# A change to a kernel

A Trainium2 kernel in raw Bass. Each change is traced through the code before it is run; then its result is given, and at the end why.

## The inputs

From the reference program:

~~~python
kernel_name = 'mk_audio_tower_d1_tok_audfeat256_r4_f00f58'
~~~

The reference program's inputs, by name, type and shape:

~~~text
x: float32 [8, 4, 750]
L0_tok_W1: float32 [64, 4]
L0_tok_b1: float32 [64]
L0_tok_W2: float32 [64, 64]
L0_tok_b2: float32 [64]
L0_tok_W3: float32 [64, 4]
L0_tok_b3: float32 [64]
L0_tok_W4: float32 [64, 64]
L0_tok_b4: float32 [64]
L0_attn_wqv_w: float32 [1536, 64]
L0_attn_wqv_b: float32 [1536]
L0_attn_wk: float32 [8, 64]
L0_attn_fanin_w: float32 [64, 64]
L0_attn_fanin_b: float32 [64]
L0_ffn_Wg: float32 [8, 64]
L0_ffn_bg: float32 [8]
L0_ffn_W1: float32 [8, 256, 64]
L0_ffn_b1: float32 [8, 256]
L0_ffn_W2: float32 [8, 64, 256]
L0_ffn_b2: float32 [8, 64]
~~~

## The kernel

This version passes the check below. Parts that the changes do not touch are left out, as marked.

~~~python
import concourse.bass as bass
from concourse import mybir
from contextlib import ExitStack
F32 = mybir.dt.float32
BF16 = mybir.dt.bfloat16
ALU = mybir.AluOpType
ACT = mybir.ActivationFunctionType
AX = mybir.AxisListType
B, DIMS, L, D = 8, 4, 750, 64
TOK = B * L
ROUNDS = 8
HALF = L // 2
CH = 125
NC = TOK // CH
NH = 8
HP = NH // 2
NE, HID = 8, 256
EPS = 1e-5
HALF_NH = NH // 2
QUADS = 8
QUARTER = HALF - HALF // 2
NT = -(-QUARTER // QUADS)
LQUADS = QUARTER - QUADS * (NT - 1)
PART = D // 2
COLS = 2 * QUARTER
GROUP = 8
NG = NT // GROUP
HBLK = -(-HALF // 32)
HPAD = 32 * HBLK
NBLK = 2 * HBLK
LBLK = HALF - 32 * (HBLK - 1)
RING = 5
ACT_NUM, ACT_DEN = 7, 16
WIN = 32 + QUADS - 1
TINY = 2.0 ** -60
TC = B * HALF
EC = 500
NQC = TC // EC
NCC = TC // CH
SUB = EC // CH
NLOADS = 1 + 4 + 16 + 8 * HALF_NH + 4 * HALF_NH
NPARTS = 1 + 2 * HALF_NH
NQS, NVS = HALF_NH, 3
VCH = 120
NVC = TC // VCH
PRODUCTS = ((0, 0), (0, 1), (1, 0), (1, 1), (0, 2), (2, 0))
LOW = -3.0e38
def reversed_half(buf, b):
    a = buf[64:128, b, L - 1:L]
    return bass.AP(a.tensor, a.offset, [list(a.ap[0]), [-HALF, 2], [-1, HALF]])
def on_scalar(i, part):
    k = 2 * i + part
    return (k + 1) * ACT_NUM // ACT_DEN > k * ACT_NUM // ACT_DEN
def quads(t):
    return LQUADS if t == NT - 1 else QUADS
def merged(t):
    return True
def steps(t):
    one = [(0, 2)] if merged(t) else [(0, 0), (0, 1)]
    return one + [(i, part) for i in range(1, quads(t)) for part in range(2)]
def scalar_step(i, part):
    return part < 2 and on_scalar(i, part)
def first_step(t):
    return sum(len(steps(u)) for u in range(t))
def made_before(t, k, scalar):
    return sum(scalar_step(*step) == scalar for u in range(t) for step in steps(u)) \
        + sum(scalar_step(*step) == scalar for step in steps(t)[:k])
STEPS = first_step(NT)
TURN = -(-STEPS // RING) * RING
class Attention:
    def __init__(self, ctx, sbuf, semaphore):
        self.qx = [sbuf(ctx, f"qx{k}", [128, 2, HALF_NH, L]) for k in range(2)]
        self.xs = [sbuf(ctx, f"xs{k}", [128, 2, 2, QUARTER]) for k in range(2)]
        self.ksum = sbuf(ctx, "ksum", [128, L], BF16)
        self.vb = [sbuf(ctx, f"vb{k}", [128, NT, D]) for k in range(2)]
        self.vf = [sbuf(ctx, f"vf{k}", [128, NBLK, D]) for k in range(2)]
        self.ex = [sbuf(ctx, f"ex{k}", [128, 32 * NBLK]) for k in range(2)]
        self.ext = [sbuf(ctx, f"ext{k}", [128, NBLK, 4, GROUP, QUADS]) for k in range(2)]
        self.pair_in = [semaphore(ctx, f"pair_in{k}") for k in range(2)]
        self.xs_stored = semaphore(ctx, "xs_stored")
        self.h_stored = semaphore(ctx, "h_stored")
        self.ks_stored = semaphore(ctx, "ks_stored")
        self.q_stored = [semaphore(ctx, f"q_stored{k}") for k in range(NQS)]
        self.v_stored = [semaphore(ctx, f"v_stored{k}") for k in range(NVS)]
    def flat_ext(self, k, lo, hi):
        return self.ext[k][lo:hi, :, :, :, :].rearrange("p k h t r -> p (k h t r)")
    def load_part(self, part, queue, n, b, g, scratch_x, scratch_qk, scratch_ks, scratch_v):
        into = self.pair_in[g]
        if part == 0:
            queue.dma_start(self.ksum[0:6 * HALF_NH, :], scratch_ks[6 * HALF_NH * g:6 * HALF_NH * (g + 1),
                                                                    bass.ds(b * L, L)]).then_inc(into, 16)
            for h in range(2):
                for a in range(2):
                    p0 = 32 * (2 * h + a)
                    queue.dma_start(self.xs[g][p0:p0 + 32, 0, :, 0:QUARTER - a],
                                    scratch_x[64 * h:64 * h + 64, bass.ds(b, 1), QUARTER * a:QUARTER * a + QUARTER - a]
                                    .rearrange("(k w) o c -> w k (o c)", k=2)).then_inc(into, 16)
            for part_w in range(2):
                for dup in range(4):
                    for k in range(2):
                        row = 64 * k + PART * part_w
                        queue.dma_start(self.qx[g][32 * dup:32 * dup + 32, part_w, k:HALF_NH:2, :],
                                        scratch_qk[bass.ds(n * 2, 2), row:row + PART, :]
                                        .rearrange("o p c -> p o c")).then_inc(into, 16)
        elif part <= HALF_NH:
            j = part - 1
            head = HALF_NH * g + j
            cols = slice(NH * D + head * D, NH * D + head * D + D)
            for h in range(2):
                for a in range(2):
                    row = b * HALF + h * TC + QUARTER * a
                    p0 = 32 * j + QUADS * (2 * h + a)
                    queue.dma_start(self.vb[g][p0:p0 + QUADS, 0:NT - 1, :],
                                    scratch_v[bass.ds(row, QUADS * (NT - 1)), cols]
                                    .rearrange("(t p) d -> p t d", p=QUADS)).then_inc(into, 16)
                    queue.dma_start(self.vb[g][p0:p0 + LQUADS - a, NT - 1, :],
                                    scratch_v[bass.ds(row + QUADS * (NT - 1), LQUADS - a), cols]).then_inc(into, 16)
        else:
            j = part - 1 - HALF_NH
            head = HALF_NH * g + j
            cols = slice(head * D, head * D + D)
            for h in range(2):
                row = b * HALF + h * TC
                queue.dma_start(self.vf[g][32 * j:32 * j + 32, h * HBLK:(h + 1) * HBLK - 1, :],
                                scratch_v[bass.ds(row, 32 * (HBLK - 1)), cols]
                                .rearrange("(t p) d -> p t d", p=32)).then_inc(into, 16)
                queue.dma_start(self.vf[g][32 * j:32 * j + LBLK, (h + 1) * HBLK - 1, :],
                                scratch_v[bass.ds(row + 32 * (HBLK - 1), LBLK), cols]).then_inc(into, 16)
def build(nc, A, out):
    scratch_qk = nc.dram_tensor("scratch_qk", (B * HP, 128, L), F32, kind="Internal").ap()
    scratch_h = nc.dram_tensor("scratch_h", (128, TC), F32, kind="Internal").ap()
    scratch_ks = nc.dram_tensor("scratch_ks", (2 * NH * 3, TOK), BF16, kind="Internal").ap()
    scratch_x = nc.dram_tensor("scratch_x", (128, B, HALF), F32, kind="Internal").ap()
    scratch_v = nc.dram_tensor("scratch_v", (TOK, 2 * NH * D), F32, kind="Internal").ap()
    whole = ExitStack()
    with whole:
        def sbuf(ctx, name, shape, dt=F32):
            return ctx.enter_context(nc.sbuf_tensor(name, shape, dt))
        def psum(ctx, name, shape):
            return ctx.enter_context(nc.psum_tensor(name, shape, F32))
        def semaphore(ctx, name):
            return ctx.enter_context(nc.semaphore(name))
# ... lines 143 to 151 left out
def phase_tokens(nc, A, sbuf, psum, semaphore, at, oacc, window, ratio, select, scratch_h, scratch_x, scratch_qk, scratch_ks, scratch_v):
    with ExitStack() as ctx:
# ... lines 154 to 167 left out
        wka = sbuf(ctx, "wka", [128, 2 * NH])
        wks = sbuf(ctx, "wks", [128, HP])
        wkr = sbuf(ctx, "wkr", [128, HP])
        wqr = sbuf(ctx, "wqr", [128, HP, 2, D])
        signs = sbuf(ctx, "signs", [128, HP, 2, 2 * NH])
        weights = semaphore(ctx, "weights")
        signs_made = semaphore(ctx, "signs_made")
        with ExitStack() as inner:
            x10 = sbuf(inner, "x10", [128, B // 2, HALF])
            x7 = at.flat_ext(0, 0, 7)[:, 0:TOK]
            state = sbuf(inner, "state", [128, B, L + 2])
            last = at.flat_ext(1, 0, 128)[:, 0:B * (L + 2)].rearrange("p (b l) -> p b l", b=B)
            ps = [psum(inner, f"ps{k}", [128, 2, 512]) for k in range(4)]
            loaded = semaphore(inner, "loaded")
            zeroed = semaphore(inner, "zeroed")
            cleared = semaphore(inner, "cleared")
            summed = semaphore(inner, "summed")
            kept_act = semaphore(inner, "kept_act")
            kept_vec = semaphore(inner, "kept_vec")
            mixed = semaphore(inner, "mixed")
            h_act = semaphore(inner, "h_act")
            h_vec = semaphore(inner, "h_vec")
            chain = semaphore(inner, "chain_a")
            NLOAD = 6
            NWB = 9
            with nc.Block() as block:
                @block.sync
                def _(sp):
# ... lines 196 to 199 left out
                    sp.dma_start(w3b[:, :], A["w3b"]).then_inc(loaded, 16)
                    sp.dma_start(x7[:, :], A["x7"]).then_inc(loaded, 16)
                    sp.dma_start(w32[:, :], A["wqv"]).then_inc(weights, 16)
                    sp.dma_start(wkc[:, :], A["wkc"]).then_inc(weights, 16)
# ... lines 204 to 212 left out
                def _(pool):
                    pool.memset(state[:, :, 0:1], 0.0).then_inc(zeroed, 1)
                    pool.memset(last[:, :, 1:2], 0.0).then_inc(zeroed, 1)
                    pool.memset(last[:, :, L:L + 1], 0.0).then_inc(zeroed, 1)
                    pool.memset(signs[:, :, :, :], 0.0).then_inc(cleared, 1)
                    pool.memset(window[:, :, :, :], 0.0).then_inc(cleared, 1)
                @block.tensor
                def _(pe):
                    pe.wait_ge(loaded, 16 * NLOAD)
                    pe.wait_ge(zeroed, 3)
                    def into(b, h, lo=0, hi=128):
                        return ps[b % 4][lo:hi, h, 0:HALF]
                    def from_input(t, p):
                        if t or p >= 2:
                            pe.wait_ge(kept_act, t * 4 + p - 1)
                            pe.wait_ge(kept_vec, t * 4 + p - 1)
                        for b in (2 * p, 2 * p + 1):
                            for h in range(2):
                                lo = 32 * (2 * (b % 2) + h)
                                mm = pe.matmul(into(b, h), w1b[lo:lo + 10, (t + 1) % 2 * (b % 2), :],
                                               x10[lo:lo + 10, p, :], start=True, stop=(t == 0))
                            if t == 0:
                                mm.then_inc(summed, 1)
# ... lines 236 to 264 left out
                    for b in range(B):
# ... lines 266 to 268 left out
                        mm.then_inc(mixed, 1)
                def two(buf, lo, p0=0, p1=128):
                    return lambda b: buf[p0:p1, b, lo:lo + L].rearrange("p (h c) -> p h c", h=2)
                @block.scalar
# ... lines 273 to 290 left out
                def _(vec):
                    links = [0]
                    def link(ins):
                        links[0] += 1
                        ins.then_inc(chain, 1)
                        vec.wait_ge(chain, links[0])
# ... lines 297 to 320 left out
                    for a in range(2):
                        diag = signs[:, :, a, :]
                        for p in range(HP):
                            for k in range(4):
                                head, lo = 2 * p + k // 2, PART * k
                                at_k = 2 * HALF_NH * (head // HALF_NH) + HALF_NH * (k % 2) + head % HALF_NH
                                vec.tensor_copy(diag[lo:lo + PART, p, at_k:at_k + 1], wks[lo:lo + PART, p:p + 1])
                    for k in range(4):
                        vec.tensor_copy(window[32 * k:32 * k + 32, :, :, QUADS - 1 + QUADS * k],
                                        wka[32 * k:32 * k + 32, :].rearrange("p (a n) -> p a n", a=2))
                    link(vec.reciprocal(ratio[:, :], wka[:, NH:2 * NH]))
# ... lines 332 to 340 left out
        with ExitStack() as inner:
# ... lines 342 to 347 left out
            xt = oacc[:, 1:, :].rearrange("p b l -> p (b l)")
            hx = at.flat_ext(1, 0, 128)[:, 0:TC]
            h_made = semaphore(inner, "h_made")
            wqs = sbuf(inner, "wqs", [128, 2, 2 * NH])
            bqs = sbuf(inner, "bqs", [4 * NH, 1])
            ks32 = cen[0:4 * NH, :]
            kparts = [sq[0:4 * NH, k * TC // 2:(k + 1) * TC // 2].bitcast(BF16) for k in range(2)]
            kparts.append(cen[64:64 + 4 * NH, 0:TC // 2].bitcast(BF16))
            qs = [at.qx[1][:, 0, k, :] for k in range(NQS)]
            vs = [at.flat_ext(0, 0, VCH)[:, k * 2048:(k + 1) * 2048].rearrange("p (h c) -> p h c", h=2) for k in range(NVS)]
            pq = psum(inner, "pq", [128, 2, 512])
            pv = [psum(inner, f"pv{k}", [128, 2, 512]) for k in range(2)]
            px = psum(inner, "px", [128, 512])
            py = psum(inner, "py", [128, 512])
            mean_sum = semaphore(inner, "mean_sum")
            var_sum = semaphore(inner, "var_sum")
            cen_made = semaphore(inner, "cen_made")
            sq_made = semaphore(inner, "sq_made")
            std_made = semaphore(inner, "std_made")
            rstd_made = semaphore(inner, "rstd_made")
            spread_made = semaphore(inner, "spread_made")
            eps_set = semaphore(inner, "eps_set")
            x_made = semaphore(inner, "x_made")
            signed = semaphore(inner, "signed")
            signed_kept = semaphore(inner, "signed_kept")
            zero_set = semaphore(inner, "zero_set")
            ks_sum = semaphore(inner, "ks_sum")
            ks_kept = semaphore(inner, "ks_kept")
            part = semaphore(inner, "part")
            q_sum = semaphore(inner, "q_sum")
            q_made = semaphore(inner, "q_made")
            v_sum = semaphore(inner, "v_sum")
            v_made = semaphore(inner, "v_made")
            prepared = semaphore(inner, "prepared")
            xs_stored, ks_stored, q_stored, v_stored = at.xs_stored, at.ks_stored, at.q_stored, at.v_stored
            def on_act(c):
                return c % 6 == 5
            def cols(c):
                return slice(c * EC, (c + 1) * EC)
            def queries_of(k):
                c = (k * VCH + VCH - 1) // EC
                lo, hi = c * EC // HALF * HP, (c + 1) * EC // HALF * HP
                mine = [i for i in range(NVC) if (i * VCH + VCH - 1) // EC == c]
                at_k = k - mine[0]
                return range(lo + at_k * (hi - lo) // len(mine), lo + (at_k + 1) * (hi - lo) // len(mine))
            def bank(c):
                return (px, py)[c % 2]
            NSTEP = 3 * (NQC - 1)
            rows_v = scratch_v.rearrange("(h c p) d -> c p h d", h=2, p=VCH)
            rows_ks = scratch_ks.rearrange("(h k) (b a t) -> k a h b t", k=3, b=B, a=2)
            with nc.Block() as block:
                @block.sync
                def _(sp):
                    for c in range(NVC):
                        if not on_act(c):
                            sp.wait_ge(v_made, 2 * c + 2)
                            sp.dma_start(rows_v[c], vs[c % NVS]).then_inc(v_stored[c % NVS], 16)
                        if c == 11:
                            sp.wait_ge(x_made, NQC)
# ... lines 407 to 418 left out
                def _(pe):
                    def mean(c):
                        if c:
                            pe.wait_ge(x_made, c)
                        pe.matmul(px[:, 0:EC], avg[:, :], ht[:, cols(c)], start=True, stop=True).then_inc(mean_sum, 1)
                    def var(c):
                        pe.wait_ge(sq_made, c + 1)
                        for k in range(SUB):
                            cc = c * SUB + k
                            mm = pe.matmul(py[0:CH, 2 * k:2 * k + 2], sq[:, cc * CH:(cc + 1) * CH], hsum[:, :], start=True, stop=True)
                        mm.then_inc(var_sum, 1)
                    def spread(c):
                        pe.wait_ge(rstd_made, c + 1)
                        for k in range(SUB):
                            for h in range(2):
                                mm = pe.matmul(px[64 * h:64 * h + 64, k * CH:(k + 1) * CH],
                                               rstd[:, SUB * c + k, h:h + 1].to_broadcast([CH, D]),
                                               ident[0:CH, 0:CH], start=True, stop=True)
                        mm.then_inc(spread_made, 1)
                    def sums(c):
                        if c == 0:
                            pe.wait_ge(x_made, NQC)
                            pe.wait_ge(std_made, NQC)
                        if c >= 2:
                            pe.wait_ge(ks_kept, c - 1)
                        pe.matmul(bank(c)[0:4 * NH, 0:EC], wqs[:, :, :].rearrange("p a h -> p (a h)"), xt[:, cols(c)],
                                  start=True, stop=True).then_inc(ks_sum, 1)
                    def step(u):
                        if u < NSTEP:
                            (mean, var, spread)[u % 3](1 + u // 3)
                        elif u < NSTEP + NQC:
                            sums(u - NSTEP)
                    def q(n):
                        b, p = n // HP, n % HP
                        pe.wait_ge(x_made, -(-(b + 1) * HALF // EC))
                        if n:
                            pe.wait_ge(q_made, n)
                        for h in range(2):
                            mm = pe.matmul(pq[:, h, 0:HALF], w32[64 * h:64 * h + 64, p * 128:(p + 1) * 128],
                                           xt[64 * h:64 * h + 64, b * HALF:(b + 1) * HALF], start=True, stop=True)
                        mm.then_inc(q_sum, 1)
                    def v(k):
                        pe.wait_ge(x_made, -(-(k + 1) * VCH // EC))
                        for f in range(2):
                            if k:
                                pe.wait_ge(v_made, 2 * k - 1 + f)
                            for h in range(2):
                                mm = pe.matmul(pv[f][0:VCH, h, :], xt[64 * h:64 * h + 64, k * VCH:(k + 1) * VCH],
                                               w32[64 * h:64 * h + 64, (1 + f) * 512:(2 + f) * 512], start=True, stop=True)
                            mm.then_inc(v_sum, 1)
# ... lines 469 to 488 left out
                def _(pool):
# ... lines 490 to 496 left out
                    pool.memset(at.vf[0][:, HBLK - 1, :], 0.0)
                    pool.memset(at.vf[0][:, NBLK - 1, :], 0.0).then_inc(prepared, 1)
                    pool.memset(at.xs[1][:, :, :, :], 0.0)
                    pool.memset(at.vb[1][:, :, :], 0.0)
# ... lines 501 to 518 left out
                def _(act):
                    def square(c):
                        act.wait_ge(cen_made, c + 1)
                        act.activation(sq[:, cols(c)], cen[:, cols(c)], ACT.Square).then_inc(sq_made, 1)
                    def root(c):
                        act.wait_ge(var_sum, c + 1)
                        act.activation(std[:, SUB * c:SUB * c + SUB, :], py[0:CH, 0:2 * SUB].rearrange("p (k a) -> p k a", a=2),
                                       ACT.Sqrt, bias=eps[0:CH, :]).then_inc(std_made, 1)
                    def sums(c):
                        act.wait_ge(ks_sum, c + 1)
                        act.activation(ks32[:, cols(c)], bank(c)[0:4 * NH, 0:EC], ACT.Identity, bias=bqs[:, :]).then_inc(ks_kept, 1)
                    def step(u):
                        if u < NSTEP and u % 3 == 0:
                            square(1 + u // 3)
                        if u < NSTEP and u % 3 == 1:
                            root(1 + u // 3)
                        if NSTEP <= u < NSTEP + NQC:
                            sums(u - NSTEP)
                    def q(n):
                        p = n % HP
                        if n >= NQS:
                            act.wait_ge(q_stored[n % NQS], 16 * (n // NQS))
                        act.wait_ge(q_sum, n + 1)
                        act.activation(qs[n % NQS].rearrange("p (h c) -> p h c", h=2), pq[:, :, 0:HALF],
                                       ACT.Identity, bias=bqw[:, p:p + 1], scale=wkr[:, p:p + 1]).then_inc(q_made, 1)
                        act.wait_ge(q_made, n + 1)
                        act.dma_start(scratch_qk[n, :, :], qs[n % NQS]).then_inc(q_stored[n % NQS], 16)
                    def store_v(k):
                        act.wait_ge(v_made, 2 * k + 2)
                        act.dma_start(rows_v[k], vs[k % NVS]).then_inc(v_stored[k % NVS], 16)
                    def first_pair(part):
                        if part == 0:
                            act.wait_ge(prepared, 1)
                            act.wait_ge(xs_stored, 16)
                            act.wait_ge(ks_stored, 96)
                            for k in range(HP):
                                act.wait_ge(q_stored[k], 16)
                            for k in range(NVS):
                                act.wait_ge(v_stored[k], 16 * len(range(k, -(-HALF // VCH), NVS)))
                        at.load_part(part, act, 0, 0, 0, scratch_x, scratch_qk, scratch_ks, scratch_v)
                    square(0)
# ... lines 560 to 576 left out
                def _(vec):
                    def center(c):
                        vec.wait_ge(mean_sum, c + 1)
                        vec.tensor_tensor(cen[:, cols(c)], ht[:, cols(c)], px[:, 0:EC], ALU.subtract).then_inc(cen_made, 1)
                    def invert(c):
                        vec.wait_ge(std_made, c + 1)
                        vec.reciprocal(rstd[:, SUB * c:SUB * c + SUB, :], std[:, SUB * c:SUB * c + SUB, :]).then_inc(rstd_made, 1)
                    def normal(c):
                        vec.wait_ge(spread_made, c + 1)
                        vec.tensor_tensor(xt[:, cols(c)], cen[:, cols(c)], px[:, 0:EC], ALU.mult).then_inc(x_made, 1)
                    def step(u):
                        if u < NSTEP:
                            (center, invert, normal)[u % 3](1 + u // 3)
                    def v(k):
                        if k >= NVS:
                            vec.wait_ge(v_stored[k % NVS], 16 * (k // NVS))
                        for f in range(2):
                            vec.wait_ge(v_sum, 2 * k + f + 1)
                            vec.tensor_tensor(vs[k % NVS][:, :, f * 512:(f + 1) * 512], pv[f][0:VCH, :, :],
                                              bv[0:VCH, f * 512:(f + 1) * 512].unsqueeze(1).to_broadcast([VCH, 2, 512]),
                                              ALU.add).then_inc(v_made, 1)
# ... lines 598 to 604 left out
def phase_attend(nc, sbuf, psum, semaphore, at, oacc, window, ratio, select, scratch_x, scratch_qk, scratch_ks, scratch_v):
    with ExitStack() as ctx:
        ring = sbuf(ctx, "ring", [128, RING, HALF_NH, L])
        qx, xs, ksum, vb, vf, ex, ext = at.qx, at.xs, at.ksum, at.vb, at.vf, at.ex, at.ext
# ... lines 609 to 616 left out
        turn_c = semaphore(ctx, "turn_c")
        halves_made = semaphore(ctx, "halves_made")
        low_made = semaphore(ctx, "low_made")
        kx_made = semaphore(ctx, "kx_made")
        made_vec = semaphore(ctx, "made_vec")
        made_act = semaphore(ctx, "made_act")
        ring_free = semaphore(ctx, "ring_free")
        sums_made = semaphore(ctx, "sums_made")
        bank_set = semaphore(ctx, "bank_set")
        ex_made = semaphore(ctx, "ex_made")
        z_made = semaphore(ctx, "z_made")
        rz_made = semaphore(ctx, "rz_made")
        a_made = semaphore(ctx, "a_made")
        ext_made = semaphore(ctx, "ext_made")
        group_done = semaphore(ctx, "group_done")
        o_kept = semaphore(ctx, "o_kept")
        NPAIR = 2 * B
        NA = made_before(NT - 1, STEPS, True)
        NV = STEPS - NA
        NM = sum(merged(t) for t in range(NT))
        KX = 400
        EXP_AT, FILL_AT, Z_AT, RZ_AT, A_AT, EXT_AT, KEEP_AT = 6, 8, 8, 9, 10, 12, 14
        BACK_AT, FORWARD_AT = 2, 5
        def rows(t):
            return len(steps(t))
        def merges_before(t):
            return sum(merged(u) for u in range(t))
        def due(place, i, t):
            return i == min(place, rows(t) - 1)
        def flat(buf):
            return buf.rearrange("p j c -> p (j c)")
        with nc.Block() as block:
            @block.sync
            def _(sp):
# ... lines 651 to 656 left out
                for k in range(NVS):
                    sp.wait_ge(at.v_stored[k], 16 * len(range(k, NVC, NVS)))
                sp.wait_ge(at.h_stored, 16)
                def load(n, b, g):
                    sp.wait_ge(group_done, n * NG + 1)
                    sp.sem_inc(turn_c, 1)
                    for part in range(NPARTS):
                        at.load_part(part, sp, n, b, g, scratch_x, scratch_qk, scratch_ks, scratch_v)
# ... lines 665 to 667 left out
                load(NPAIR - 1, B - 1, 1)
                sp.wait_ge(group_done, NPAIR * NG + 1)
                sp.sem_inc(pair_in[0], 16 * NLOADS)
            @block.tensor
            def _(pe):
                def back(T, g, t, b):
                    pe.wait_ge(a_made, T + 3)
                    if t == 0:
                        pe.wait_ge(o_kept, b * 2 + (g + 1))
                    for u in range(4):
                        h, w0 = u // 2, 32 * (u % 2)
                        pe.matmul(acc[g][32 * u:32 * u + 32, 0:COLS], vb[g][:, t, w0:w0 + 32],
                                  ex[t % 2][:, h * HPAD:h * HPAD + COLS],
                                  start=(t == 0), stop=False, skip_group_check=True)
                def forward(T, g, q, part, parts):
# ... lines 683 to 694 left out
                    if part == parts - 1:
                        mm.then_inc(group_done, 1)
                def sums(g, b):
                    pe.wait_ge(pair_in[g], b * (16 * NLOADS) + 16 * NLOADS)
# ... lines 699 to 709 left out
                def tile(n, g, t, b):
                    T = n * NT + t
# ... lines 712 to 716 left out
                    for i, (quad, part) in enumerate(steps(t)):
# ... lines 718 to 734 left out
                        if i == FORWARD_AT and t % GROUP:
                            if t >= GROUP:
                                forward(n * NT + (t // GROUP * GROUP - 1), g, t // GROUP - 1, t % GROUP - 1, GROUP - 1)
                            else:
                                forward(n * NT - 1, 1 - g, NG - 1, t % GROUP - 1, GROUP - 1)
                pe.matmul(acc[1][:, 0:HALF], zero[:, 0:128], zero[:, 0:HALF], start=True, stop=False, skip_group_check=True)
                pe.matmul(acc[1][:, HALF:COLS], zero[:, 0:128], zero[:, 0:COLS - HALF], start=True, stop=False, skip_group_check=True)
                for h in range(2):
                    mm = pe.matmul(sc[1][:, h, 0:HALF], zero[:, 0:128], zero[:, 0:HALF], start=True, stop=True)
                mm.then_inc(ring_free, RING)
                sums(0, 0)
                with pe.Fori(0, B) as b:
# ... lines 747 to 750 left out
                back(NPAIR * NT - 1, 1, NT - 1, B)
                forward(NPAIR * NT - 1, 1, NG - 1, 0, 1)
            @block.scalar
            def _(act):
                def finish(par, done):
                    act.wait_ge(ring_free, done)
                    act.activation(ex[par][:, :].rearrange("p (h c) -> p h c", h=2)[:, :, 0:HALF], sc[par][:, :, 0:HALF],
                                   ACT.Exp, scale=-2.0 / D ** 0.5,
                                   accum_out=zsum[:, par:par + 1]).then_inc(ex_made, 1)
                def pair(b, g):
                    n = b * 2 + g
                    act.wait_ge(pair_in[g], b * (16 * NLOADS) + 16 * NLOADS)
                    act.mul(xs[g][:, 1, :, :], xs[g][:, 0, :, :], -0.5).then_inc(halves_made, 1)
                    act.wait_ge(halves_made, n + 1)
                    for t in range(NT):
                        for i, (quad, part) in enumerate(steps(t)):
                            k = first_step(t) + i
                            c = QUADS * t + quad
                            if scalar_step(quad, part):
                                act.wait_ge(ring_free, n * TURN + (k + 1))
                                act.activation(flat(ring[:, k % RING, :, :]), flat(qx[g][:, part, :, :]), ACT.Abs,
                                               bias=xs[g][:, 1, part, c:c + 1], scale=0.5).then_inc(made_act, 1)
                            if due(EXP_AT, i, t):
                                finish((t + 1) % 2, n * TURN + (first_step(t) + RING))
                with act.Fori(0, B) as b:
                    pair(b, 0)
                    pair(b, 1)
                act.wait_ge(ring_free, NPAIR * TURN + RING)
                finish((NT - 1) % 2, NPAIR * TURN + RING)
            @block.vector
            def _(vec):
                def key_sums(pairs, g):
                    vec.wait_ge(sums_made, pairs)
                    vec.tensor_scalar(kx[:, g, :], kept[:, 0, KX:KX + NT], -0.5, None, ALU.mult).then_inc(kx_made, 1)
                def fill(pairs, g, t, done):
                    par = t % 2
                    vec.wait_ge(kx_made, pairs)
                    vec.wait_ge(ex_made, done)
                    if merged(t):
                        vec.tensor_scalar(sc[par][:, :, 0:HALF], kept[:, :, 0:HALF], kx[:, g, t:t + 1], None,
                                          ALU.add).then_inc(bank_set, 1)
                    else:
                        vec.tensor_copy(sc[par][:, :, 0:HALF], kept[:, :, 0:HALF]).then_inc(bank_set, 1)
                def both(n, g, t):
                    slot = first_step(t) % RING
                    c = QUADS * t
                    for j in range(HALF_NH):
                        vec.tensor_scalar(ring[:, slot, j, :], qx[g][:, 0, j, :], xs[g][:, 0, 0, c:c + 1],
                                          ratio[:, HALF_NH * g + j:HALF_NH * g + j + 1], ALU.max, ALU.mult).then_inc(low_made, 1)
                    vec.wait_ge(low_made, n * (HALF_NH * NM) + HALF_NH * (merges_before(t) + 1))
                    vec.scalar_tensor_tensor(flat(ring[:, slot, :, :]), flat(qx[g][:, 1, :, :]), xs[g][:, 0, 1, c:c + 1],
                                             flat(ring[:, slot, :, :]), ALU.max, ALU.add).then_inc(made_vec, 1)
                def add_one(T, par):
                    vec.wait_ge(ex_made, T + 3)
                    vec.tensor_scalar(rz[:, par:par + 1], zsum[:, par:par + 1], 1.0, None, ALU.add).then_inc(z_made, 1)
                def invert(T, par):
                    vec.wait_ge(z_made, T + 2)
                    vec.reciprocal(rz[:, par:par + 1], rz[:, par:par + 1]).then_inc(rz_made, 1)
                def scale(T, par):
                    vec.wait_ge(rz_made, T + 2)
                    vec.tensor_scalar(ex[par][:, :], ex[par][:, :], rz[:, par:par + 1], None,
                                      ALU.mult).then_inc(a_made, 1)
                def turn(T, n, g, t):
                    vec.wait_ge(a_made, T + 3)
                    if t == 0 and g == 0:
                        for k in range(NVS):
                            vec.wait_ge(at.v_stored[k], 16 * len(range(k, NVC, NVS)))
                    if t == NT - 1 and g == 1:
                        vec.wait_ge(at.h_stored, 16)
                    if t % GROUP == 0:
                        vec.wait_ge(group_done, n * NG + (t // GROUP + 3))
                    vec.transpose(ext[(NG * g + t // GROUP) % 2][:, :, :, t % GROUP, :],
                                  ex[t % 2][:, :]).then_inc(ext_made, 1)
                def keep(n, g, slot):
                    vec.wait_ge(group_done, n * NG + 4)
                    mine = oacc[:, bass.ds(slot, 1), :].rearrange("p o c -> p (o c)")
                    if g == 0:
                        vec.tensor_copy(mine, acc[g][:, 0:HALF]).then_inc(o_kept, 1)
                    else:
                        vec.tensor_tensor(mine, mine, acc[g][:, 0:HALF], ALU.add).then_inc(o_kept, 1)
                def pair(b, g):
                    n = b * 2 + g
                    vec.wait_ge(pair_in[g], b * (16 * NLOADS) + 16 * NLOADS)
                    vec.wait_ge(halves_made, n + 1)
                    for t in range(NT):
                        T = n * NT + (t - 1)
                        par = (t + 1) % 2
                        for i, (quad, part) in enumerate(steps(t)):
                            k = first_step(t) + i
                            c = QUADS * t + quad
                            if not scalar_step(quad, part):
                                vec.wait_ge(ring_free, n * TURN + (k + 1))
                            if part == 2:
                                both(n, g, t)
                            elif not scalar_step(quad, part):
                                vec.tensor_scalar(flat(ring[:, k % RING, :, :]), flat(qx[g][:, part, :, :]),
                                                  xs[g][:, 0, part, c:c + 1], xs[g][:, 1, part, c:c + 1],
                                                  ALU.max, ALU.add).then_inc(made_vec, 1)
                            if due(FILL_AT, i, t):
                                if t == NT - 1:
                                    key_sums(n + 2, 1 - g)
                                    fill(n + 2, 1 - g, 0, n * NT + (t + 2))
                                else:
                                    fill(n + 1, g, t + 1, n * NT + (t + 2))
                            if due(Z_AT, i, t):
                                add_one(T, par)
                            if due(RZ_AT, i, t):
                                invert(T, par)
                            if due(A_AT, i, t):
                                scale(T, par)
                            if due(EXT_AT, i, t):
                                if t:
                                    turn(T, n, g, t - 1)
                                else:
                                    turn(T, n, 1 - g, NT - 1)
                            if t == GROUP and due(KEEP_AT, i, t):
                                keep(n, 1 - g, b + g)
                key_sums(1, 0)
                fill(1, 0, 0, 1)
                with vec.Fori(0, B) as b:
                    pair(b, 0)
                    pair(b, 1)
                T = NPAIR * NT - 1
                add_one(T, 1)
                invert(T, 1)
                scale(T, 1)
                turn(T, NPAIR, 1, NT - 1)
                keep(NPAIR, 1, B)
def phase_feed(nc, A, out, sbuf, psum, semaphore, scratch_h, oacc):
    with ExitStack() as ctx:
        h2 = sbuf(ctx, "h2", [128, TC])
        hx = sbuf(ctx, "hx", [128, TC])
        h_in = semaphore(ctx, "h_in")
# ... lines 884 to 917 left out
        py = psum(ctx, "py_d", [128, 512])
        w_first = semaphore(ctx, "w_first")
        w_gate = semaphore(ctx, "w_gate")
        w_up = semaphore(ctx, "w_up")
        w_down = semaphore(ctx, "w_down")
        eps_set = semaphore(ctx, "eps_set_d")
        pick_set = semaphore(ctx, "pick_set")
        sg_made = semaphore(ctx, "sg_made")
        g_made = semaphore(ctx, "g_made")
        y_sum = semaphore(ctx, "y_sum")
        h_made = semaphore(ctx, "h_made")
        mean_sum = semaphore(ctx, "mean_sum_d")
        cen_made = semaphore(ctx, "cen_made_d")
        sq_made = semaphore(ctx, "sq_made_d")
        var_sum = semaphore(ctx, "var_sum_d")
        std_made = semaphore(ctx, "std_made_d")
        rstd_made = semaphore(ctx, "rstd_made_d")
        spread_made = semaphore(ctx, "spread_made_d")
        x_made = semaphore(ctx, "x_made_d")
        gate_sum = semaphore(ctx, "gate_sum")
        gate_kept = semaphore(ctx, "gate_kept")
        chain = semaphore(ctx, "chain_d")
        shifted = semaphore(ctx, "shifted")
        gexp = semaphore(ctx, "gexp")
        combined = semaphore(ctx, "combined")
        c_turned = semaphore(ctx, "c_turned")
        c_first = semaphore(ctx, "c_first")
        c_left = semaphore(ctx, "c_left")
        c_second = semaphore(ctx, "c_second")
        c_third = semaphore(ctx, "c_third")
        c_zero = semaphore(ctx, "c_zero")
        up = semaphore(ctx, "up")
        relu_made = semaphore(ctx, "relu_made")
        c_sum = semaphore(ctx, "c_sum")
        c_kept = semaphore(ctx, "c_kept")
        down = semaphore(ctx, "down")
        c_used = semaphore(ctx, "c_used")
        y_added = semaphore(ctx, "y_added")
        y_turned = semaphore(ctx, "y_turned")
        y_kept = semaphore(ctx, "y_kept")
        res_out = [semaphore(ctx, f"res_out{k}") for k in range(2)]
        view = out.rearrange("b (h k p) d -> b k p h d", h=2, k=HALF // CH)
        NI = NQC * NE
        FAN_AT, MEAN_AT, VAR_AT, SPREAD_AT, GATE_AT, SHARE_AT, TURN_AT = 0, 1, 2, 3, 4, 6, 1
        def cols(c):
            return slice(c * EC, (c + 1) * EC)
# ... lines 964 to 987 left out
            def _(pool):
                pool.memset(eps[:, :], EPS).then_inc(eps_set, 1)
                pool.memset(cp[:, :], 0.0).then_inc(c_zero, 1)
                pool.wait_ge(w_first, 48)
                pool.tensor_copy(hsum[:, 0:1], avg[:, 0:1]).then_inc(eps_set, 1)
                pool.tensor_copy(hsum[:, 1:2], avg[:, 127:128]).then_inc(eps_set, 1)
                pool.wait_ge(w_down, 48)
                pool.tensor_copy(pick[:, :, :], pick32[:, :, :]).then_inc(pick_set, 1)
            @block.tensor
            def _(pe):
                def fan(c):
                    pe.wait_ge(g_made, c + 1)
                    if c:
                        pe.wait_ge(x_made, c)
                    pe.matmul(px[:, 0:EC], fant[:, :], sg[:, cols(c)], start=True, stop=True).then_inc(y_sum, 1)
                def mean(c):
                    pe.wait_ge(h_made, c + 1)
                    pe.matmul(px[:, 0:EC], avg[:, :], h2[:, cols(c)], start=True, stop=True).then_inc(mean_sum, 1)
                def var(c):
                    pe.wait_ge(sq_made, c + 1)
                    if c >= 2:
                        pe.wait_ge(y_kept, c - 1)
                    for k in range(SUB):
                        mm = pe.matmul(py[0:CH, 2 * k:2 * k + 2], sq[:, k * CH:(k + 1) * CH], hsum[:, :], start=True, stop=True)
                    mm.then_inc(var_sum, 1)
                def spread(c):
                    pe.wait_ge(rstd_made, c + 1)
                    for k in range(SUB):
                        for h in range(2):
                            mm = pe.matmul(px[64 * h:64 * h + 64, k * CH:(k + 1) * CH],
                                           rstd[:, k, h:h + 1].to_broadcast([CH, D]), ident[0:CH, 0:CH], start=True, stop=True)
                    mm.then_inc(spread_made, 1)
                def gates(c):
                    pe.wait_ge(x_made, c + 1)
                    for k in range(SUB):
                        mm = pe.matmul(py[0:CH, 2 * NE * k:2 * NE * (k + 1)], xt[:, c * EC + k * CH:c * EC + (k + 1) * CH],
                                       wgt[:, :], start=True, stop=True)
                    mm.then_inc(gate_sum, 1)
                def turn_shares(c):
                    pe.wait_ge(combined, c + 1)
                    for k in range(SUB):
                        mm = pe.transpose(py[0:2 * NE, k * CH:(k + 1) * CH],
                                          comb[:, k, :, :].rearrange("p a e -> p (a e)"), ident[0:CH, 0:CH])
                    mm.then_inc(c_turned, 1)
                def turns(c):
                    pe.wait_ge(y_added, NE * (c + 1))
                    if c + 1 < NQC:
                        pe.wait_ge(c_left, c + 2)
                    for s in range(SUB):
                        mm = pe.transpose(py[0:CH, s * 128:(s + 1) * 128], acc[c % 2][:, s * CH:(s + 1) * CH], ident[:, :])
                    mm.then_inc(y_turned, 1)
                def ups(n):
                    c, e = n // NE, n % NE
                    pe.wait_ge(x_made, c + 1)
                    for u in range(2):
                        if n:
                            pe.wait_ge(relu_made, 2 * n - 1 + u)
                        m = (2 * e + u) * 128
                        for h in range(2):
                            mm = pe.matmul(pu[u][:, h, 0:EC], w1t[64 * h:64 * h + 64, m:m + 128],
                                           xt[64 * h:64 * h + 64, cols(c)], start=True, stop=True)
                        mm.then_inc(up, 1)
                def shares(n):
                    c, e = n // NE, n % NE
                    pe.wait_ge(c_third, c + 1)
                    if n:
                        pe.wait_ge(c_kept, n)
                    pe.matmul(pc[:, 0:EC], pick[:, e, :], cp[:, cols(c)], start=True, stop=True).then_inc(c_sum, 1)
                def downs(n):
                    e = n % NE
                    pe.wait_ge(relu_made, 2 * n + 2)
                    if n:
                        pe.wait_ge(c_used, n)
                    for u in range(2):
                        for h in range(2):
                            mm = pe.matmul(pd[64 * h:64 * h + 64, 0:EC], w2t[:, e, u, :], hid[n % 2][:, u, h, :],
                                           start=(u == 0), stop=(u == 1))
                    mm.then_inc(down, 1)
# ... lines 1066 to 1103 left out
                def swish(c):
                    act.activation(sg[:, cols(c)], flat[:, cols(c)], ACT.Sigmoid, scale=1.702).then_inc(sg_made, 1)
                def square(c):
                    act.wait_ge(cen_made, c + 1)
                    if c:
                        act.wait_ge(var_sum, c)
                    act.activation(sq[:, :], cen[:, :], ACT.Square).then_inc(sq_made, 1)
                def root(c):
                    act.wait_ge(var_sum, c + 1)
                    act.activation(std[:, :, :], py[0:CH, 0:2 * SUB].rearrange("p (k a) -> p k a", a=2), ACT.Sqrt,
                                   bias=eps[0:CH, :]).then_inc(std_made, 1)
                def exps(c):
                    act.wait_ge(shifted, c + 1)
                    act.activation(gex[:, :, :, :], gex[:, :, :, :], ACT.Exp).then_inc(gexp, 1)
                def first(c):
                    act.wait_ge(c_turned, c + 1)
                    act.copy(cp[0:2 * NE, cols(c)], py[0:2 * NE, 0:EC]).then_inc(c_first, 1)
                def second(c):
                    act.wait_ge(c_left, c + 1)
                    act.copy(cp[32:32 + 2 * NE, cols(c)], crest[:, :]).then_inc(c_second, 1)
                def relu(n):
                    e = n % NE
                    if n >= 2:
                        act.wait_ge(down, n - 1)
                    for u in range(2):
                        act.wait_ge(up, 2 * n + u + 1)
                        act.activation(hid[n % 2][:, u, :, :], pu[u][:, :, 0:EC], ACT.Relu,
                                       bias=b1c[:, 2 * e + u:2 * e + u + 1]).then_inc(relu_made, 1)
                def keep(n):
                    act.wait_ge(c_sum, n + 1)
                    if n >= 2:
                        act.wait_ge(c_used, n - 1)
                    act.copy(cb[n % 2][:, :], pc[:, 0:EC]).then_inc(c_kept, 1)
                def emit(c):
                    act.wait_ge(y_turned, c + 1)
                    if c >= 2:
                        act.wait_ge(res_out[c % 2], 16 * SUB * (c // 2))
                    act.copy(res[c % 2][:, :, :, :].rearrange("p s h d -> p (s h d)"), py[0:CH, :]).then_inc(y_kept, 1)
# ... lines 1142 to 1174 left out
                def link(ins):
                    links[0] += 1
                    ins.then_inc(chain, 1)
                    vec.wait_ge(chain, links[0])
                def gated(c):
                    vec.wait_ge(sg_made, c + 1)
                    vec.tensor_tensor(sg[:, cols(c)], flat[:, cols(c)], sg[:, cols(c)], ALU.mult).then_inc(g_made, 1)
                def added(c):
                    vec.wait_ge(y_sum, c + 1)
                    vec.scalar_tensor_tensor(h2[:, cols(c)], px[:, 0:EC], fbc[:, 0:1], hx[:, cols(c)],
                                             ALU.add, ALU.add).then_inc(h_made, 1)
                def center(c):
                    vec.wait_ge(mean_sum, c + 1)
                    vec.tensor_tensor(cen[:, :], h2[:, cols(c)], px[:, 0:EC], ALU.subtract).then_inc(cen_made, 1)
                def invert(c):
                    vec.wait_ge(std_made, c + 1)
                    vec.reciprocal(rstd[:, :, :], std[:, :, :]).then_inc(rstd_made, 1)
                def normal(c):
                    vec.wait_ge(spread_made, c + 1)
                    vec.tensor_tensor(xt[:, cols(c)], cen[:, :], px[:, 0:EC], ALU.mult).then_inc(x_made, 1)
                def rows(buf):
                    return buf[:, :, :, :].rearrange("p c a e -> p (c a) e")
                def each(buf):
                    return buf[:, :].unsqueeze(2).to_broadcast([CH, 2 * SUB, NE])
                def first_largest(scores, top, onehot, scratch):
                    link(vec.reduce_max(top[:, :], rows(scores), axis=AX.X))
                    link(vec.tensor_tensor(rows(scratch), rows(scores), each(top), ALU.is_equal))
                    link(vec.tensor_tensor(rows(scratch), rows(scratch),
                                           first_of[:, :].unsqueeze(1).to_broadcast([CH, 2 * SUB, NE]), ALU.mult))
                    link(vec.reduce_max(gpick[:, :], rows(scratch), axis=AX.X))
                    link(vec.tensor_tensor(rows(onehot), rows(scratch), each(gpick), ALU.is_equal))
# ... lines 1206 to 1219 left out
                def left(c):
                    vec.wait_ge(c_first, c + 1)
                    vec.tensor_tensor(crest[:, :], py[0:2 * NE, 0:EC], cp[0:2 * NE, cols(c)], ALU.subtract).then_inc(c_left, 1)
                def third(c):
                    vec.wait_ge(c_second, c + 1)
                    vec.tensor_tensor(cp[64:64 + 2 * NE, cols(c)], crest[:, :], cp[32:32 + 2 * NE, cols(c)],
                                      ALU.subtract).then_inc(c_third, 1)
# ... lines 1227 to 1275 left out
def arrange(inputs):
# ... lines 1277 to 1313 left out
    return {
# ... lines 1315 to 1320 left out
        "wkc": wk.reshape(HP, 128).T, "wkd": np.tile(wk.reshape(NH, 2, PART).transpose(2, 1, 0).reshape(PART, 2 * NH), (4, 1)),
# ... lines 1322 to 1329 left out
def kernel(**inputs):
# ... lines 1331 to 1335 left out
    for name, a in arrange(inputs).items():
        a = np.ascontiguousarray(a)
        arrays[f"in_{name}"] = a
        aps[name] = nc.dram_tensor(f"in_{name}", a.shape, F32, kind="ExternalInput").ap()
    out = nc.dram_tensor("out_h", (B, L, D), F32, kind="ExternalOutput").ap()
# ... lines 1341 to 1344 left out
~~~

## The check

Each version is built for the chip and then run in the instruction-level simulator with its race detector on. The run must end, and the outputs must be finite and agree with the reference within bounds. A version can fail by a data race, a semaphore race, a deadlock, NaN or inf, wrong values, a read of memory that it has not written, or a refusal by the build. The simulator fills memory that was never written with NaN and refuses most reads of bytes that still belong to an earlier tile.

## Change 1, to the kernel above

~~~diff
--- before.py
+++ after.py
@@ -23,13 +23,13 @@
 LQUADS = QUARTER - QUADS * (NT - 1)
 PART = D // 2
 COLS = 2 * QUARTER
-GROUP = 8
+GROUP = 6
 NG = NT // GROUP
 HBLK = -(-HALF // 32)
 HPAD = 32 * HBLK
 NBLK = 2 * HBLK
 LBLK = HALF - 32 * (HBLK - 1)
-RING = 5
+RING = 6
 ACT_NUM, ACT_DEN = 7, 16
 WIN = 32 + QUADS - 1
 TINY = 2.0 ** -60
@@ -75,7 +75,8 @@
         self.vb = [sbuf(ctx, f"vb{k}", [128, NT, D]) for k in range(2)]
         self.vf = [sbuf(ctx, f"vf{k}", [128, NBLK, D]) for k in range(2)]
         self.ex = [sbuf(ctx, f"ex{k}", [128, 32 * NBLK]) for k in range(2)]
-        self.ext = [sbuf(ctx, f"ext{k}", [128, NBLK, 4, GROUP, QUADS]) for k in range(2)]
+        self.exts = sbuf(ctx, "exts", [128, 2, NBLK, 4, GROUP, QUADS])
+        self.ext = [self.exts[:, k, :, :, :, :] for k in range(2)]
         self.pair_in = [semaphore(ctx, f"pair_in{k}") for k in range(2)]
         self.xs_stored = semaphore(ctx, "xs_stored")
         self.h_stored = semaphore(ctx, "h_stored")
@@ -83,7 +84,7 @@
         self.q_stored = [semaphore(ctx, f"q_stored{k}") for k in range(NQS)]
         self.v_stored = [semaphore(ctx, f"v_stored{k}") for k in range(NVS)]
     def flat_ext(self, k, lo, hi):
-        return self.ext[k][lo:hi, :, :, :, :].rearrange("p k h t r -> p (k h t r)")
+        return self.exts[lo:hi, k, :, :, :, :].rearrange("p k h t r -> p (k h t r)")
     def load_part(self, part, queue, n, b, g, scratch_x, scratch_qk, scratch_ks, scratch_v):
         into = self.pair_in[g]
         if part == 0:
@@ -174,9 +175,9 @@
         signs_made = semaphore(ctx, "signs_made")
         with ExitStack() as inner:
             x10 = sbuf(inner, "x10", [128, B // 2, HALF])
-            x7 = at.flat_ext(0, 0, 7)[:, 0:TOK]
+            x7 = at.qx[0][0:7, :, :, :].rearrange("p a j c -> p (a j c)")
             state = sbuf(inner, "state", [128, B, L + 2])
-            last = at.flat_ext(1, 0, 128)[:, 0:B * (L + 2)].rearrange("p (b l) -> p b l", b=B)
+            last = at.exts[:, :, :, :, :, :].rearrange("p a k h t r -> p (a k h t r)")[:, 0:B * (L + 2)].rearrange("p (b l) -> p b l", b=B)
             ps = [psum(inner, f"ps{k}", [128, 2, 512]) for k in range(4)]
             loaded = semaphore(inner, "loaded")
             zeroed = semaphore(inner, "zeroed")
@@ -354,7 +355,8 @@
             kparts = [sq[0:4 * NH, k * TC // 2:(k + 1) * TC // 2].bitcast(BF16) for k in range(2)]
             kparts.append(cen[64:64 + 4 * NH, 0:TC // 2].bitcast(BF16))
             qs = [at.qx[1][:, 0, k, :] for k in range(NQS)]
-            vs = [at.flat_ext(0, 0, VCH)[:, k * 2048:(k + 1) * 2048].rearrange("p (h c) -> p h c", h=2) for k in range(NVS)]
+            vs = [at.flat_ext(0, 0, VCH)[:, k * 2048:(k + 1) * 2048].rearrange("p (h c) -> p h c", h=2) for k in range(NVS - 1)]
+            vs.append(at.qx[1][0:VCH, 1, :, :].rearrange("p j c -> p (j c)")[:, 0:2048].rearrange("p (h c) -> p h c", h=2))
             pq = psum(inner, "pq", [128, 2, 512])
             pv = [psum(inner, f"pv{k}", [128, 2, 512]) for k in range(2)]
             px = psum(inner, "px", [128, 512])
@@ -782,10 +784,9 @@
                 def key_sums(pairs, g):
                     vec.wait_ge(sums_made, pairs)
                     vec.tensor_scalar(kx[:, g, :], kept[:, 0, KX:KX + NT], -0.5, None, ALU.mult).then_inc(kx_made, 1)
-                def fill(pairs, g, t, done):
+                def fill(pairs, g, t):
                     par = t % 2
                     vec.wait_ge(kx_made, pairs)
-                    vec.wait_ge(ex_made, done)
                     if merged(t):
                         vec.tensor_scalar(sc[par][:, :, 0:HALF], kept[:, :, 0:HALF], kx[:, g, t:t + 1], None,
                                           ALU.add).then_inc(bank_set, 1)
@@ -818,11 +819,11 @@
                     if t == NT - 1 and g == 1:
                         vec.wait_ge(at.h_stored, 16)
                     if t % GROUP == 0:
-                        vec.wait_ge(group_done, n * NG + (t // GROUP + 3))
+                        vec.wait_ge(group_done, n * NG + (t // GROUP + NG))
                     vec.transpose(ext[(NG * g + t // GROUP) % 2][:, :, :, t % GROUP, :],
                                   ex[t % 2][:, :]).then_inc(ext_made, 1)
                 def keep(n, g, slot):
-                    vec.wait_ge(group_done, n * NG + 4)
+                    vec.wait_ge(group_done, n * NG + (NG + 1))
                     mine = oacc[:, bass.ds(slot, 1), :].rearrange("p o c -> p (o c)")
                     if g == 0:
                         vec.tensor_copy(mine, acc[g][:, 0:HALF]).then_inc(o_kept, 1)
@@ -847,11 +848,12 @@
                                                   xs[g][:, 0, part, c:c + 1], xs[g][:, 1, part, c:c + 1],
                                                   ALU.max, ALU.add).then_inc(made_vec, 1)
                             if due(FILL_AT, i, t):
+                                vec.wait_ge(ex_made, n * NT + (t + 2))
                                 if t == NT - 1:
                                     key_sums(n + 2, 1 - g)
-                                    fill(n + 2, 1 - g, 0, n * NT + (t + 2))
+                                    fill(n + 2, 1 - g, 0)
                                 else:
-                                    fill(n + 1, g, t + 1, n * NT + (t + 2))
+                                    fill(n + 1, g, t + 1)
                             if due(Z_AT, i, t):
                                 add_one(T, par)
                             if due(RZ_AT, i, t):
@@ -866,7 +868,7 @@
                             if t == GROUP and due(KEEP_AT, i, t):
                                 keep(n, 1 - g, b + g)
                 key_sums(1, 0)
-                fill(1, 0, 0, 1)
+                fill(1, 0, 0)
                 with vec.Fori(0, B) as b:
                     pair(b, 0)
                     pair(b, 1)
~~~

### Trace

1. The hunks in the diff's order.
 - Constants: `GROUP` 8 to 6 and `RING` 5 to 6. `NG`, `TURN`, the ext shape and the ring follow.
 - `self.exts` replaces two ext buffers; `self.ext[k]` is a view of it, and `flat_ext` slices it.
 - `x7` moves to `qx[0][0:7]`, and `last` spans both halves of `exts`.
 - `vs[2]` moves to `qx[1][0:VCH, 1]`.
 - `fill` loses its `ex_made` wait, which now stands before the in-loop fill; the prologue fill has none.
 - `turn` and `keep` use `NG` where 3 and 4 stood.

2. Numbers. HALF=375, QUARTER=188, NT=24, LQUADS=4, NBLK=24. NG goes from 3 to 4, and 24 divides by 6 exactly. STEPS = 23*15+7 = 352, and TURN goes from 355 to 354. A ring slot is 4*750*4 = 12000 B, so the ring grows by 12000 B. Each ext shrinks from 24576 to 18432 B, 12288 B in all. Attend therefore needs 288 B less, and space closes.

3. Ring slots across a pair: does the restart at slot 0 hit an unread slot? Step k of pair n waits `n * TURN + (k + 1)`. With the initial `then_inc(ring_free, RING)`, that means n*354+k-5 steps counted. For k=0 this is 349 counts in the previous pair, so step 348 (348%6=0), the last user of slot 0, is consumed. For k=4, slot 4 was last used at 346. For k=6 in the same pair, step 0 is consumed. The two padding counts are in left-out lines of `tile`, which gave 3 before; taken from TURN they fit.

4. Aliases in the first token block. `last` needs 8*752 = 6016 elements; one half has 24*4*6*8 = 4608 and the whole has 9216. It fits only across both halves, so x7 must leave. `qx[0]` per partition is 2*4*750 = 6000 = TOK, exactly x7's width. Would the load of x7 meet another user of `qx[0]`? The printed ones are `first_pair`, in the later token block, and attend. The x7 DMA counts in `loaded`, and the PE waits `16 * NLOAD`. No printed line overlaps it.

5. The second token block. `hx` takes 3000 of the 4608 elements of half 1. `vs[0]` and `vs[1]` end at 4096 of half 0. `vs[2]` takes 2048 of the 3000 elements of `qx[1][:, 1]`, while `qs` uses only `qx[1][:, 0]`. Reuse inside the block is ordered by `vec.wait_ge(v_stored[k % NVS], 16 * (k // NVS))`.
 These stores can outlive the block, so who next writes `qx[1]`? `load_part` on sp for pair 1 does, and sp first runs `sp.wait_ge(at.v_stored[k], 16 * len(range(k, NVC, NVS)))` for every k. The DMA pages of the Trainium skill make the full completion count the point at which a transfer has landed, and these waits ask for all stores of that slot. That line closes the new place.

6. First writes to ext in attend. The first turn is `turn(-1, 0, 1, 23)`: index (4*1+3)%2 = 1, the half with `hx`, and the condition `t == NT - 1 and g == 1` waits `h_stored`. Next is `turn` with g=0, t=0: index 0, the half with `vs[0]` and `vs[1]`, after all `v_stored`. Both guards still match their half. Later groups run 0,1,0,1 and, with NG even, 0,1,0,1 again in the next pair, so the alternation holds.

7. What does the opening forward of pair -1 read? It uses the half that holds group 3, and the opening turn fills only one of six t positions. `hx` wrote elements 0 to 2999 and `last` wrote 0 to 1407 of half 1, so 3000 to 4607 come from no printed line. Before the change, `last` reached 6016 of 6144, which also left 128 elements with no printed writer. The memsets in the pool's left-out lines and the body of `forward` decide this; neither shows a fault. The result lands in slot 0 of `oacc`, which `oacc[:, 1:, :]` skips in the token phase.

8. Group counts. For sp, `load` of pair n needs the last group of pair n-2, global index (n-1)*NG-1, and waits `n * NG + 1`. So group m done reads as m+NG+2, meaning a start value of NG plus the opening forward. With the old NG=3, `keep` at n*3+4 gives the same offset 5, and `turn` at m+3 means group m-2 done. With NG=4, the new `turn` waits m+4, again group m-2; `keep` waits n*4+5, the last group of pair n-1. The unchanged load formula fits only a start value that follows NG. The line that sets it is left out; a literal 3 there would hang `keep` at tile 6.

9. Does the PE reach these counts in time? Forward parts for t%6 = 1..5 are 0..4 of 5. Group m-2 finishes in the last tile of group m-1, and the first turn of group m comes at tile 6k+1 step 12, after that. `keep` is at tile 6, and the previous pair's last forward part is at tile 5. Tile 23 has 7 rows, FORWARD_AT=5 exists, and its part is 4, the last. The closing `forward(..., NG - 1, 0, 1)` brings the count to 64+5 = 69, which `keep(NPAIR, 1, B)` awaits. The schedule closes.

10. The moved `ex_made` wait. In the loop, the value n*24+t+2 is the same, and it still precedes the write of `sc[(t+1)%2]` that ACT's `finish` reads. At t=23 it now precedes `key_sums`. Could ACT depend on that `key_sums`? `finish` there waits `ring_free` for steps of tiles up to 22, whose bank was filled earlier, so no cycle forms.
 The prologue fill writes `sc[0]` and reads `kept` and `kx`. `sums_made` and `kx_made` guard the inputs; of the `sc` banks the printed PE prologue zeroes only `sc[1]`, and ACT's first `finish` takes par 1. Nothing printed touches `sc[0]` earlier, so the dropped wait guarded no data there. The next wait asks for 2, the initial count and the first finish together.

11. Legality. The transpose output is a view of 24 by 4 by 8, strides 192, 48 and 1, the same dimension count as before, with only a fixed offset for k. Partitions still come from dim 0, as the SBUF page of the Trainium skill requires. `vs[2]` starts at partition 0 like its siblings.

12. Weighing. The riskiest new access is the store buffer in `qx[1]`, closed by sp's `v_stored` waits before the load. The counts rewritten with NG agree with load, turn and keep, and no printed line shows a fault. What stays open is the start value of `group_done` and the fill of the ext tail, both in left-out lines. The forecast is a pass.

Verdict before the run: it passes the check (chance of passing: 73 in 100).

### Result

The version passed the check. It also gave the right result on a Trainium2 chip.

## Why change 1 passed

A near version failed with a semaphore race:

~~~text
SemaphoreRace: DVE (I-13075) waits for semaphore $154 ex_made >= 1, which can be met by SP (I-1745) (incremented it to 1) and also by Activation (I-11662) (incremented it to 2): on hardware the wait may pass after either.
~~~

From that version to this one:

~~~diff
--- before.py
+++ after.py
@@ -785,8 +785,7 @@
                     vec.wait_ge(sums_made, pairs)
                     vec.tensor_scalar(kx[:, g, :], kept[:, 0, KX:KX + NT], -0.5, None, ALU.mult).then_inc(kx_made, 1)
-                def fill(pairs, g, t, done):
+                def fill(pairs, g, t):
                     par = t % 2
                     vec.wait_ge(kx_made, pairs)
-                    vec.wait_ge(ex_made, done)
                     if merged(t):
                         vec.tensor_scalar(sc[par][:, :, 0:HALF], kept[:, :, 0:HALF], kx[:, g, t:t + 1], None,
@@ -850,9 +849,10 @@
                                                   ALU.max, ALU.add).then_inc(made_vec, 1)
                             if due(FILL_AT, i, t):
+                                vec.wait_ge(ex_made, n * NT + (t + 2))
                                 if t == NT - 1:
                                     key_sums(n + 2, 1 - g)
-                                    fill(n + 2, 1 - g, 0, n * NT + (t + 2))
+                                    fill(n + 2, 1 - g, 0)
                                 else:
-                                    fill(n + 1, g, t + 1, n * NT + (t + 2))
+                                    fill(n + 1, g, t + 1)
                             if due(Z_AT, i, t):
                                 add_one(T, par)
@@ -869,5 +869,5 @@
                                 keep(n, 1 - g, b + g)
                 key_sums(1, 0)
-                fill(1, 0, 0, 1)
+                fill(1, 0, 0)
                 with vec.Fori(0, B) as b:
                     pair(b, 0)
~~~

The weak place is the first `ex_made` wait. SP brings the count to 1 and ACT's first `finish` brings it to 2. The near version still had the prologue call `fill(1, 0, 0, 1)` with `vec.wait_ge(ex_made, done)`, and the message names exactly these two increments for that wait of 1.

The kernel before the change carried the same wait and passed because `RING` was 5. In tile 0 ACT makes steps 1, 3 and 5 before its `finish` at step 6. Step 5 waits `ring_free` for 6; the start gave 5, so the PE had first to consume step 0, which DVE makes after the prologue fill. With `RING = 6` the start alone gives 6, and `finish` also asks only 6. ACT can then raise `ex_made` to 2 before DVE has passed its wait.

This version drops that wait. The first one left, `vec.wait_ge(ex_made, n * NT + (t + 2))`, asks for 2, which needs both increments. The third cannot come early: tile 1's `finish` waits `ring_free` for 21, so 15 consumed steps, among them step 13, which DVE makes after that wait. That the PE consumes only made steps rests on left-out lines of `tile`. No data needed the dropped wait: the first `finish` reads `sc[1]`, the prologue writes `sc[0]`. The rule comes from the message: a wait must not be satisfiable by different unordered increments.

The trace in hindsight. The forecast was right. Step 10 decided it, with "guarded no data there" and the wait for 2, but it never asked whether ACT's increment could overtake the old wait of 1 once `RING` is 6.

Step 8 is false in "a literal 3 there would hang `keep` at tile 6". The `turn` for t=0 runs in tile 1 and waits `group_done` for 4; the opening forward could add to 3 only at tile 5, so DVE would stop in tile 1 (not run).

Steps 3, 7 and 8 rested on left-out lines: the ring padding, the ext tail and the start value of `group_done`. The pass settles these doubts for the simulator, and the correct chip run agrees.

To carry over. When a ring is deepened, recount how far each engine can run on the initial credits, and check for every wait on a shared counter that the next increment is ordered after the wait or after the increments that the wait counts.
